# Edge phase: ring of four destination one-hot buffers and alternating scatter one-hot buffers shared by both group streams

A Trainium2 kernel in raw Bass, reviewed for correctness before it was run.

## The reference

~~~python
import numpy as np
import jax
import jax.numpy as jnp
def _softmax(x, axis=-1):
    return jax.nn.softmax(x, axis=axis)
def _gelu(x):
    return jax.nn.gelu(x, approximate=True)
def _silu(x):
    return jax.nn.silu(x)
def _sigmoid(x):
    return jax.nn.sigmoid(x)
def _layernorm(x, axis=-1, eps=1e-05):
    m = jnp.mean(x, axis=axis, keepdims=True)
    v = jnp.var(x, axis=axis, keepdims=True)
    return (x - m) / jnp.sqrt(v + eps)
def _scatter_add(tgt, idx, src, axis=0):
    return tgt.at[idx].add(src)
def _segment_sum(src, seg, n):
    return jax.ops.segment_sum(src, seg, n)
kernel_name = 'mk_gnn_preln_d4_gnn_r16_21765d'
def setup_inputs(seed: int=0):
    np.random.seed(seed)
    _w = jnp.asarray
    def _rec_inputs():
        import jax
        import jax.numpy as jnp
        _gk = jax.random.key(seed)
        x = -0.0003713 + 1 * jax.random.normal(jax.random.fold_in(_gk, 1), (3125, 128), jnp.float32)
        src = jax.random.randint(jax.random.fold_in(_gk, 2), (100000,), 0, 3125, jnp.int32)
        dst = jnp.minimum((3125 * jax.random.uniform(jax.random.fold_in(_gk, 3), (100000,)) ** 2.0).astype(jnp.int32), 49999)
        _o = jnp.argsort(dst, stable=True)
        src = src[_o]
        dst = dst[_o]
        edge_weight = jax.random.uniform(jax.random.fold_in(_gk, 13), (100000,), jnp.float32, 0.0, 1)
        edge_weight1 = -0.000152433 + 0.999798 * jax.random.normal(jax.random.fold_in(_gk, 14), (100000, 1), jnp.float32)
        return (x, src, dst, edge_weight, edge_weight1)
    x, src, dst, edge_weight, edge_weight1 = _rec_inputs()
    def _L0_gnn_setup():
        import jax, jax.numpy as jnp
        import numpy as np
        N = 6250
        E = 40000
        D = 128
        def _weighted_mean_agg(ft, w, src, dst, n_nodes):
            m = ft[src] * w[:, None]
            msum = jax.ops.segment_sum(m, dst, num_segments=n_nodes)
            wsum = jax.ops.segment_sum(w, dst, num_segments=n_nodes)
            safe = jnp.where(wsum > 0, wsum, 1.0)
            return jnp.where((wsum > 0)[:, None], msum / safe[:, None], 0.0)
        key = jax.random.key(seed)
        ks = jax.random.split(key, 10)
        s = 1.0 / np.sqrt(D)
        feat = jax.random.normal(ks[0], (N, D), jnp.float32)
        w = jax.random.uniform(ks[1], (E,), jnp.float32)
        src = jax.random.randint(ks[2], (E,), 0, N, dtype=jnp.int32)
        dst = jax.random.randint(ks[3], (E,), 0, N, dtype=jnp.int32)
        W1 = jax.random.uniform(ks[4], (D, D), jnp.float32, -s, s)
        W2 = jax.random.uniform(ks[5], (D, D), jnp.float32, -s, s)
        sg = 1.0 / np.sqrt(D)
        w_ih = jax.random.uniform(ks[6], (3 * D, 2 * D), jnp.float32, -sg, sg)
        w_hh = jax.random.uniform(ks[7], (3 * D, D), jnp.float32, -sg, sg)
        b_ih = jax.random.uniform(ks[8], (3 * D,), jnp.float32, -sg, sg)
        b_hh = jax.random.uniform(ks[9], (3 * D,), jnp.float32, -sg, sg)
        return {'feat': feat, 'w': w, 'src': src, 'dst': dst, 'W1': W1, 'W2': W2, 'w_ih': w_ih, 'w_hh': w_hh, 'b_ih': b_ih, 'b_hh': b_hh}
    _L0_gnn_all = _L0_gnn_setup()
    _L0_gnn_in = {k: v for k, v in _L0_gnn_all.items() if k in ('W1', 'W2', 'w_ih', 'w_hh', 'b_ih', 'b_hh')}
    del _L0_gnn_all
    def _L1_gnn_setup():
        import jax, jax.numpy as jnp
        import numpy as np
        N = 6250
        E = 200000
        D = 128
        K = 3
        key = jax.random.key(seed)
        k1, k2, k3, k4, k5 = jax.random.split(key, 5)
        x = jax.random.normal(k1, (N, D), dtype=jnp.float32)
        edge_row = jax.random.randint(k2, (E,), 0, N, dtype=jnp.int32)
        edge_col = jax.random.randint(k3, (E,), 0, N, dtype=jnp.int32)
        edge_val = jax.random.uniform(k4, (E,), dtype=jnp.float32)
        alpha_logits = jax.random.normal(k5, (K + 1,), dtype=jnp.float32)
        return {'x': x, 'edge_row': edge_row, 'edge_col': edge_col, 'edge_val': edge_val, 'alpha_logits': alpha_logits}
    _L1_gnn_all = _L1_gnn_setup()
    _L1_gnn_in = {k: v for k, v in _L1_gnn_all.items() if k in ('alpha_logits',)}
    del _L1_gnn_all
    def _L2_gnn_setup():
        import jax, jax.numpy as jnp
        import numpy as np
        H = 2
        C = 128
        K_ORDER = 4
        BETA = 0.5
        def _gcn_conv(x, row, col, deg_inv, n):
            msg = x[row]
            agg = jax.ops.segment_sum(msg, col, num_segments=n)
            return agg * deg_inv[:, None, None]
        def _attn_conv(qs, ks, vs):
            n = qs.shape[0]
            kvs = jnp.einsum('lhm,lhd->hmd', ks, vs)
            qkvs = jnp.einsum('nhm,hmd->nhd', qs, kvs)
            vs_sum = vs.sum(axis=0)
            num = qkvs + vs_sum[None, :, :]
            ks_sum = ks.sum(axis=0)
            qks_sum = jnp.einsum('nhm,hm->nh', qs, ks_sum)[:, :, None]
            den = qks_sum + jnp.asarray(n, qs.dtype)
            return num / den
        key = jax.random.key(seed)
        ks = jax.random.split(key, 8)
        N, E = (6250, 100000)
        x = jax.random.normal(ks[0], (N, C), jnp.float32)
        edge_index = jax.random.randint(ks[1], (2, E), 0, N, jnp.int64)
        s_in = 1.0 / np.sqrt(C)
        s_out = 1.0 / np.sqrt(H * C * (K_ORDER + 1))
        Wq_w = jax.random.normal(ks[2], (C, H * C), jnp.float32) * s_in
        Wq_b = jax.random.normal(ks[3], (H * C,), jnp.float32) * s_in
        Wk_w = jax.random.normal(ks[4], (C, H * C), jnp.float32) * s_in
        Wk_b = jax.random.normal(ks[5], (H * C,), jnp.float32) * s_in
        Wo_w = jax.random.normal(ks[6], (H * C * (K_ORDER + 1), C), jnp.float32) * s_out
        Wo_b = jax.random.normal(ks[7], (C,), jnp.float32) * s_out
        return {'x': x, 'edge_index': edge_index, 'Wq_w': Wq_w, 'Wq_b': Wq_b, 'Wk_w': Wk_w, 'Wk_b': Wk_b, 'Wo_w': Wo_w, 'Wo_b': Wo_b}
    _L2_gnn_all = _L2_gnn_setup()
    _L2_gnn_in = {k: v for k, v in _L2_gnn_all.items() if k in ('Wq_w', 'Wq_b', 'Wk_w', 'Wk_b', 'Wo_w', 'Wo_b')}
    del _L2_gnn_all
    def _L3_gnn_setup():
        import jax, jax.numpy as jnp
        import numpy as np
        N_NODES = 625
        N_EDGES = 40000
        HID = 128
        key = jax.random.key(seed)
        ks = jax.random.split(key, 8)
        h = jax.random.normal(ks[0], (N_NODES, HID), dtype=jnp.float32)
        edge_index = jax.random.randint(ks[1], (2, N_EDGES), 0, N_NODES, dtype=jnp.int64)
        edge_attr = jax.random.normal(ks[2], (N_EDGES, 1), dtype=jnp.float32)
        s1 = 1.0 / np.sqrt(2 * HID + 1)
        s2 = 1.0 / np.sqrt(HID)
        s3 = 1.0 / np.sqrt(2 * HID)
        return {'h': h, 'edge_index': edge_index, 'edge_attr': edge_attr, 'msg_w1': jax.random.normal(ks[3], (2 * HID + 1, HID), dtype=jnp.float32) * s1, 'msg_b1': jnp.zeros((HID,), dtype=jnp.float32), 'msg_w2': jax.random.normal(ks[4], (HID, HID), dtype=jnp.float32) * s2, 'msg_b2': jnp.zeros((HID,), dtype=jnp.float32), 'upd_w1': jax.random.normal(ks[5], (2 * HID, HID), dtype=jnp.float32) * s3, 'upd_b1': jnp.zeros((HID,), dtype=jnp.float32), 'upd_w2': jax.random.normal(ks[6], (HID, HID), dtype=jnp.float32) * s2, 'upd_b2': jnp.zeros((HID,), dtype=jnp.float32)}
    _L3_gnn_all = _L3_gnn_setup()
    _L3_gnn_in = {k: v for k, v in _L3_gnn_all.items() if k in ('msg_w1', 'msg_b1', 'msg_w2', 'msg_b2', 'upd_w1', 'upd_b1', 'upd_w2', 'upd_b2')}
    del _L3_gnn_all
    return {'x': x, 'src': src, 'dst': dst, 'edge_weight': edge_weight, 'edge_weight1': edge_weight1, 'L0_gnn_W1': _L0_gnn_in['W1'], 'L0_gnn_W2': _L0_gnn_in['W2'], 'L0_gnn_w_ih': _L0_gnn_in['w_ih'], 'L0_gnn_w_hh': _L0_gnn_in['w_hh'], 'L0_gnn_b_ih': _L0_gnn_in['b_ih'], 'L0_gnn_b_hh': _L0_gnn_in['b_hh'], 'L1_gnn_alpha_logits': _L1_gnn_in['alpha_logits'], 'L2_gnn_Wq_w': _L2_gnn_in['Wq_w'], 'L2_gnn_Wq_b': _L2_gnn_in['Wq_b'], 'L2_gnn_Wk_w': _L2_gnn_in['Wk_w'], 'L2_gnn_Wk_b': _L2_gnn_in['Wk_b'], 'L2_gnn_Wo_w': _L2_gnn_in['Wo_w'], 'L2_gnn_Wo_b': _L2_gnn_in['Wo_b'], 'L3_gnn_msg_w1': _L3_gnn_in['msg_w1'], 'L3_gnn_msg_b1': _L3_gnn_in['msg_b1'], 'L3_gnn_msg_w2': _L3_gnn_in['msg_w2'], 'L3_gnn_msg_b2': _L3_gnn_in['msg_b2'], 'L3_gnn_upd_w1': _L3_gnn_in['upd_w1'], 'L3_gnn_upd_b1': _L3_gnn_in['upd_b1'], 'L3_gnn_upd_w2': _L3_gnn_in['upd_w2'], 'L3_gnn_upd_b2': _L3_gnn_in['upd_b2']}
def reference(x, src, dst, edge_weight, edge_weight1, L0_gnn_W1, L0_gnn_W2, L0_gnn_w_ih, L0_gnn_w_hh, L0_gnn_b_ih, L0_gnn_b_hh, L1_gnn_alpha_logits, L2_gnn_Wq_w, L2_gnn_Wq_b, L2_gnn_Wk_w, L2_gnn_Wk_b, L2_gnn_Wo_w, L2_gnn_Wo_b, L3_gnn_msg_w1, L3_gnn_msg_b1, L3_gnn_msg_w2, L3_gnn_msg_b2, L3_gnn_upd_w1, L3_gnn_upd_b1, L3_gnn_upd_w2, L3_gnn_upd_b2):
    import jax
    import jax.numpy as jnp
    def _L0_gnn_ref(feat, w, src, dst, W1, W2, w_ih, w_hh, b_ih, b_hh):
        import jax, jax.numpy as jnp
        import numpy as np
        N = 6250
        E = 40000
        D = 128
        def _weighted_mean_agg(ft, w, src, dst, n_nodes):
            m = ft[src] * w[:, None]
            msum = jax.ops.segment_sum(m, dst, num_segments=n_nodes)
            wsum = jax.ops.segment_sum(w, dst, num_segments=n_nodes)
            safe = jnp.where(wsum > 0, wsum, 1.0)
            return jnp.where((wsum > 0)[:, None], msum / safe[:, None], 0.0)
        n = feat.shape[0]
        neigh1 = _weighted_mean_agg(feat, w, src, dst, n)
        neigh2 = _weighted_mean_agg(feat, w, dst, src, n)
        hn = jnp.concatenate([neigh1 @ W1.T, neigh2 @ W2.T], axis=1)
        gi = hn @ w_ih.T + b_ih
        gh = feat @ w_hh.T + b_hh
        i_r, i_z, i_n = jnp.split(gi, 3, axis=1)
        h_r, h_z, h_n = jnp.split(gh, 3, axis=1)
        r = jax.nn.sigmoid(i_r + h_r)
        z = jax.nn.sigmoid(i_z + h_z)
        nn_ = jnp.tanh(i_n + r * h_n)
        return nn_ + z * (feat - nn_)
    def _L1_gnn_ref(x, edge_row, edge_col, edge_val, alpha_logits):
        import jax, jax.numpy as jnp
        import numpy as np
        N = 6250
        E = 200000
        D = 128
        K = 3
        n = x.shape[0]
        alpha = jax.nn.softmax(alpha_logits)
        def spmm(X):
            return jax.ops.segment_sum(edge_val[:, None] * X[edge_col], edge_row, num_segments=n)
        Yk = x
        Y = alpha[0] * Yk
        for k in range(1, alpha.shape[0]):
            Yk = spmm(Yk)
            Y = Y + alpha[k] * Yk
        return Y
    def _L2_gnn_ref(x, edge_index, Wq_w, Wq_b, Wk_w, Wk_b, Wo_w, Wo_b):
        import jax, jax.numpy as jnp
        import numpy as np
        H = 2
        C = 128
        K_ORDER = 4
        BETA = 0.5
        def _gcn_conv(x, row, col, deg_inv, n):
            msg = x[row]
            agg = jax.ops.segment_sum(msg, col, num_segments=n)
            return agg * deg_inv[:, None, None]
        def _attn_conv(qs, ks, vs):
            n = qs.shape[0]
            kvs = jnp.einsum('lhm,lhd->hmd', ks, vs)
            qkvs = jnp.einsum('nhm,hmd->nhd', qs, kvs)
            vs_sum = vs.sum(axis=0)
            num = qkvs + vs_sum[None, :, :]
            ks_sum = ks.sum(axis=0)
            qks_sum = jnp.einsum('nhm,hm->nh', qs, ks_sum)[:, :, None]
            den = qks_sum + jnp.asarray(n, qs.dtype)
            return num / den
        n = x.shape[0]
        row, col = (edge_index[0], edge_index[1])
        deg = jax.ops.segment_sum(jnp.ones(row.shape[0], x.dtype), col, num_segments=n)
        deg_inv = jnp.where(deg > 0, 1.0 / deg, 0.0)
        query = (x @ Wq_w + Wq_b).reshape(n, H, C)
        key = (x @ Wk_w + Wk_b).reshape(n, H, C)
        qs = query / jnp.linalg.norm(query, axis=2, keepdims=True)
        ks = key / jnp.linalg.norm(key, axis=2, keepdims=True)
        x0 = jnp.broadcast_to(x[:, None, :], (n, H, C))
        terms = [x0]
        for _ in range(K_ORDER):
            prev = terms[-1]
            gcn_i = _gcn_conv(prev, row, col, deg_inv, n)
            attn_i = _attn_conv(qs, ks, prev)
            terms.append(BETA * gcn_i + attn_i)
        xcat = jnp.concatenate(terms, axis=-1)
        xcat = xcat.reshape(n, H * C * (K_ORDER + 1))
        return (xcat @ Wo_w + Wo_b) / H
    def _L3_gnn_ref(h, edge_index, edge_attr, msg_w1, msg_b1, msg_w2, msg_b2, upd_w1, upd_b1, upd_w2, upd_b2):
        import jax, jax.numpy as jnp
        import numpy as np
        N_NODES = 625
        N_EDGES = 40000
        HID = 128
        src, dst = (edge_index[0], edge_index[1])
        m_in = jnp.concatenate([h[src], h[dst], edge_attr], axis=1)
        msg = jax.nn.relu(m_in @ msg_w1 + msg_b1) @ msg_w2 + msg_b2
        agg = jax.ops.segment_sum(msg, dst, num_segments=h.shape[0])
        upd_in = jnp.concatenate([h, agg], axis=1)
        upd = jax.nn.relu(upd_in @ upd_w1 + upd_b1) @ upd_w2 + upd_b2
        return h + upd
    edge_index = jnp.stack([src, dst])
    h = jnp.maximum(_layernorm(x, axis=-1), 0.0)
    x = x + _L0_gnn_ref(h, edge_weight, src, dst, L0_gnn_W1, L0_gnn_W2, L0_gnn_w_ih, L0_gnn_w_hh, L0_gnn_b_ih, L0_gnn_b_hh)
    h = jnp.maximum(_layernorm(x, axis=-1), 0.0)
    x = x + _L1_gnn_ref(h, src, dst, edge_weight, L1_gnn_alpha_logits)
    h = jnp.maximum(_layernorm(x, axis=-1), 0.0)
    x = x + _L2_gnn_ref(h, edge_index, L2_gnn_Wq_w, L2_gnn_Wq_b, L2_gnn_Wk_w, L2_gnn_Wk_b, L2_gnn_Wo_w, L2_gnn_Wo_b)
    h = jnp.maximum(_layernorm(x, axis=-1), 0.0)
    x = x + _L3_gnn_ref(h, edge_index, edge_weight1, L3_gnn_msg_w1, L3_gnn_msg_b1, L3_gnn_msg_w2, L3_gnn_msg_b2, L3_gnn_upd_w1, L3_gnn_upd_b1, L3_gnn_upd_w2, L3_gnn_upd_b2)
    return x
_drawn_inputs = setup_inputs
def setup_inputs(seed=0):
    import zlib
    import numpy as np
    out = dict(_drawn_inputs(seed))
    spreads = {'L3_gnn_msg_b1': (0.0, 2.0),
     'L3_gnn_msg_b2': (0.0, 0.8),
     'L3_gnn_upd_b1': (0.0, 2.0),
     'L3_gnn_upd_b2': (0.0, 2.0)}
    factors = {'edge_weight1': 64.0,
     'L0_gnn_b_hh': 3.755,
     'L2_gnn_Wq_w': 64.0,
     'L2_gnn_Wq_b': 64.0,
     'L2_gnn_Wk_w': 64.0,
     'L2_gnn_Wk_b': 64.0,
     'L2_gnn_Wo_w': 25.003,
     'L2_gnn_Wo_b': 64.0,
     'L3_gnn_msg_w1': 2.741}
    for name, (base, spread) in spreads.items():
        noise = np.random.default_rng([zlib.crc32(name.encode()), seed]).standard_normal(out[name].shape)
        drawn = base * np.exp(spread * noise) if base else spread * noise
        out[name] = jnp.asarray(drawn.astype(out[name].dtype))
    for name, factor in factors.items():
        out[name] = (out[name] * factor).astype(out[name].dtype)
    return out
~~~

## The kernel before

This version passed the check below.

Parts that the change does not touch are left out, as marked.

~~~python
import concourse.bass as bass
from concourse import mybir
from contextlib import ExitStack
F32 = mybir.dt.float32
F16 = mybir.dt.float16
BF16 = mybir.dt.bfloat16
I32 = mybir.dt.int32
I16 = mybir.dt.int16
ALU = mybir.AluOpType
ACT = mybir.ActivationFunctionType
AX = mybir.AxisListType
N = 3125
E = 100000
D = 128
B = 125
NB = N // B
WPB = 10
WIN = (12, 13)
NW = NB * WPB
TE = 128
CT = 7
NT = CT * 128
PAD = 4000
FAR = 100000.0
RANGE_BITS = 10
RANGE = 1 << RANGE_BITS
KW = tuple(n * NB for n in WIN)
KEVEN = KW[1] + 1
SPANS = 128
COUNTS_AT = 2 * SPANS
HEADS = 2
ORDER = 4
HOPS = 3
EPS = 1e-5
SORTED = 352
GROUP = 8
ROUNDS = (E // TE + 1 - SORTED + GROUP - 1) // GROUP
AHEAD = 4
LOTS, PER_LOT = 80, 16
MOST_TILES = LOTS * PER_LOT
MOST_GROUPS = MOST_TILES // GROUP
MORE = (MOST_GROUPS - ROUNDS) // 2
DSTS = NB + 1
EMPTY = 127
ROUND = 1.5 * 2 ** 23
BIAS_QK = 4 * D
BIAS_MESSAGE = BIAS_QK + 2 * HEADS * D
BIAS_EDGE = BIAS_MESSAGE + D
CHUNKS = [(c, min(512, N - c)) for c in range(0, N, 512)]
GROUPS = [(g, min(4, NB - g)) for g in range(0, NB, 4)]
class Counter:
    def __init__(self, eng):
        self.eng = eng
        self.reg = eng.alloc_register()
        eng.reg_mov(self.reg, 0)
    def next(self):
        self.eng.reg_add(self.reg, self.reg, 1)
        return self.eng.snap(self.reg)
# ... lines 59 to 65 left out
class Phase:
# ... lines 67 to 72 left out
    def __exit__(self, *a):
        done = self.ctx.__exit__(*a)
        self.used.extend(self.sems)
        if len(self.used) > 80:
            self.nc.clear_and_free_semaphores(list(self.used))
            self.nc.all_engine_barrier()
            self.used.clear()
        return done
    def sb(self, name, shape, dt=F32):
        return self.ctx.enter_context(self.nc.sbuf_tensor(f"{self.name}_{name}", shape, dt))
    def ps(self, name="ps"):
        return self.ctx.enter_context(self.nc.psum_tensor(f"{self.name}_{name}", [128, 8, 512], F32))
    def sem(self, name):
        sem = self.nc.alloc_semaphore(f"{self.name}_{name}")
        self.sems.append(sem)
        return sem
def bc(ap, n):
    return ap.unsqueeze(2).to_broadcast([ap.shape[0], ap.shape[1], n])
SPLIT = ((0, 112), (112, B))
LANDED = 16 * len(SPLIT)
# ... lines 93 to 97 left out
def setup_phase(nc, g, dr, io):
    with Phase(nc, "setup") as ph:
# ... lines 100 to 140 left out
        STEP = 2.0 ** -17
        ROUND = 1.5 * 2 ** 23
        CONST = 11
        full = E // TE
        rows, tail = full - 128 * (CT - 1), E - full * TE
        def pair(k):
            return ps[:, 2 * k:2 * k + 2, :].rearrange("p a k -> p (a k)")[:, 0:NT]
        def place(k, c):
            return ps[:, 2 * k + c // 4, (c % 4) * 128:(c % 4) * 128 + 128]
        @block.sync
# ... lines 151 to 174 left out
        def _(pool):
# ... lines 176 to 187 left out
            PAIR = sum(WIN)
# ... lines 189 to 331 left out
def edge_groups(g, ph):
    ends = g.ends
    s_ends = ph.sem("ends")
    ROUND = 1.5 * 2 ** 23
# ... lines 336 to 343 left out
class bias_rows:
    def __init__(self, g, io, w, ph, work):
        self.g, self.io, self.w = g, io, w
        n = g.bias_rows.shape[1]
# ... lines 348 to 370 left out
class Norm:
    SQUARES = 18
    SCALED = 10
# ... lines 374 to 416 left out
PAIR, QUAD, SHARED = 2, 4, 3
ROWS_KEPT = 5
SLOT_OF = [2, 1] * 4 + [4, 0, 1, 2, 0, 1, 2, 3] * 2 + [4]
# ... lines 420 to 475 left out
class Ring:
    def __init__(self, eng, depth):
# ... lines 478 to 480 left out
        eng.reg_mov(self.turn, 0)
    def next(self):
        self.eng.reg_add(self.turn, self.turn, 1)
        n = self.eng.snap(self.turn)
        self.eng.reg_mov(self.place, n & (self.depth - 1))
        return n, self.eng.snap(self.place, min_val=0, max_val=self.depth - 1)
class Places:
    LANES, SCALED, KEYS, OWN, SIZE = 0, 256, 512, 840, 1024
# ... lines 489 to 498 left out
def build_phase(nc, g, dr, io, w):
    with Phase(nc, "build") as ph:
        SLOTS, DEPTH = 12, 4
        RING = 10
# ... lines 503 to 531 left out
        NG = len(GROUPS)
        MOVES = [[2, 6], [0, 1, 3, 4, 5]]
        OF = [len(m) for m in MOVES]
        N1_UP_TO = [0, 4, 7, 10, 13, 16, 19, 22, 25, 25]
        SUM_AT = (2, 4, 6, 8, 9)
        PAIRS = 4
# ... lines 538 to 540 left out
        def count_bank(j, parity):
            return 2 + (j + 2 * (parity or 0)) % 4
        def in_psum(bank, j):
            return ps[:, bank, 0:KW[j % 2]].rearrange("p (k h) -> p h k", h=NB)
        def in_block(tile, j):
            at = (j // 2) * sum(WIN) + (j % 2) * WIN[0]
            return tile[:, :, at:at + WIN[j % 2]]
        def place_of(q, place, at):
            return 5 * q + place if at is None else RING + place - 1
        def before(d, j, parity, back):
# ... lines 551 to 571 left out
        def _(v):
            spans = Spans(v, g, Ring(v, DEPTH))
            v.tensor_scalar(minus[:], g.ident[:], -1.0, None, ALU.mult).then_inc(s_minus, 1)
            def one(q, e):
                def tile(place, t, n, r):
                    at = bass.ds(t, 1)
                    s = place_of(q, place, r)
                    v.wait_ge(s_free[s], n)
                    v.tensor_scalar(places[s].wide(r, Places.LANES), g.key_id[:, 0:128], g.lane[:, at], g.one_w3[:, at],
                                    ALU.is_equal, ALU.mult).then_inc(s_lanes[s], 1)
                    v.tensor_scalar(places[s].keys(r, KW[q] + q), g.key_id[:, 0:KW[q] + q], g.key[:, at],
                                    g.win_base[:, q, bass.ds(e, 1)], ALU.subtract, ALU.is_equal).then_inc(s_keys[s], 1)
                return tile
            def row_sums(f, parity, i):
# ... lines 586 to 588 left out
                if i == 4:
                    last.then_inc(s_sum, 1)
            def low(w, j, parity):
                v.wait_ge(s_high, w + 1)
# ... lines 593 to 615 left out
            for i in MOVES[0]:
                move(v, v.tensor_copy, NB - 1, SLOT_OF[NB - 1], earlier(NB - 1) * LANDED + 1, 0, i)
            v.wait_ge(s_sum, NB + 1)
            v.tensor_reduce(g.wsum_src[:], rowsum[:].rearrange("p f h -> p h f"), AX.X, ALU.add)
        @block.scalar
        def _(a):
            spans = Spans(a, g, Ring(a, DEPTH))
            def one(q):
                def tile(place, t, n, r):
                    s = place_of(q, place, r)
                    a.wait_ge(s_lanes[s], n)
                    a.wait_ge(s_free[s], n)
                    a.activation(places[s].wide(r, Places.SCALED), places[s].narrow(r, Places.LANES, 1), ACT.Copy,
                                 scale=g.w12[:, bass.ds(t, 1)]).then_inc(s_scaled[s], 1)
                return tile
            def out_of_psum(w, j, parity, d, pair):
                a.wait_ge(s_opened, w + 2)
                if j == 0 and d is not None:
                    a.wait_ge(s_cntout[parity], (pair + 1 - parity) * (2 * LANDED) + 1)
                    a.wait_ge(s_n1, d)
                    a.wait_ge(s_sum, d)
                a.activation(in_block(cnt[parity][0], j), in_psum(count_bank(j, parity), j), ACT.Copy,
                             accum_out=g.winsum[:, bass.ds(w, 1)]).then_inc(s_high, 1)
                a.activation(in_block(adj[parity], j), in_psum(weight_bank(j), j), ACT.Copy).then_inc(s_weight, 1)
            def low(w, j, parity):
# ... lines 641 to 669 left out
        def _(pe):
            counts = Counts(pe, g, Ring(pe, DEPTH))
            pe.wait_ge(s_minus, 1)
            def one(j, parity):
                def tile(place, n, r):
                    s, first = place_of(j % 2, place, r), place == 0
                    moving = places[s].keys(r, KW[j % 2])
# ... lines 677 to 684 left out
                    for i in range(2):
                        last = pe.matmul(ps[:, weight_bank(j), 0:KW[j % 2]], places[s].narrow(r, Places.SCALED, i), moving,
                                         start=False, stop=False, skip_group_check=True)
                    last.then_inc(s_free[s], 1)
                return tile
            def rest(w, j, parity):
# ... lines 691 to 763 left out
def program(nc, io, out):
    ctx = ExitStack()
    Phase.used.clear()
    with ctx:
        def sb(name, shape, dt=F32):
            return ctx.enter_context(nc.sbuf_tensor(name, shape, dt))
        g, dr, w = Obj(), Obj(), Obj()
        dr.cnt = nc.dram_tensor("cnt_panels", (2, NB, B, N), BF16, kind="Internal").ap()
        dr.adj_t = nc.dram_tensor("adj_rows", (NB, B, N), F32, kind="Internal").ap()
        dr.dst_rows = nc.dram_tensor("dst_rows", (NT * 128,), I16, kind="Internal").ap()
        dr.ea_rows = nc.dram_tensor("ea_rows", (9, NT * 128), BF16, kind="Internal").ap()
        dr.table = nc.dram_tensor("src_table", (N, D), F32, kind="Internal").ap()
        dr.slots = nc.dram_tensor("slots", (MOST_TILES * 128, 2), F32, kind="Internal").ap()
        dr.slot_lane = nc.dram_tensor("slot_lanes", (MOST_TILES * 128,), I16, kind="Internal").ap()
        dr.slot_dst = nc.dram_tensor("slot_dst", (MOST_TILES * 128,), I16, kind="Internal").ap()
        dr.slot_ea = nc.dram_tensor("slot_ea", (MOST_TILES * 128,), F32, kind="Internal").ap()
        dr.sources = nc.dram_tensor("tile_sources", (MOST_TILES,), I32, kind="Internal").ap()
        dr.ranges = nc.dram_tensor("group_ranges", (MOST_GROUPS, 2), I32, kind="Internal").ap()
# ... lines 782 to 796 left out
        with ExitStack() as gates:
            def sb_gates(name, shape, dt=F32):
                return gates.enter_context(nc.sbuf_tensor(name, shape, dt))
# ... lines 800 to 808 left out
            g.s_stored = [nc.alloc_semaphore(f"stored{i}") for i in range(ROWS_KEPT)]
            g.ends = sb_gates("ends", [1, 2, NT // GROUP])
            with ExitStack() as building:
                def sb_build(name, shape, dt=F32):
                    return building.enter_context(nc.sbuf_tensor(name, shape, dt))
# ... lines 814 to 823 left out
        attention_and_messages(nc, g, dr, io, out)
def transposed(pe, ps, bank, in_, ident, blocks, sem):
    for j, b in enumerate(blocks):
        last = pe.transpose(ps[:, bank, j * B:(j + 1) * B], in_(b), ident[0:B, 0:B])
# ... lines 828 to 836 left out
class EdgeSort:
    BANK = 7
    AFTER = {4: 0, 9: 1, 11: 2, 13: 3}
    def __init__(self, ph, g, dr, io, y_t, ps):
        J = SORTED
# ... lines 842 to 871 left out
    def sync(self, sp):
        J = SORTED
# ... lines 874 to 928 left out
    def vector(self, v):
# ... lines 930 to 986 left out
        def mask(s):
            if s >= 3:
                v.wait_ge(self.s_put, s - 2)
            v.tensor_scalar(self.mask[s % 3], self.key, float(s), None, ALU.is_equal).then_inc(self.s_mask, 1)
        def count(s):
            v.wait_ge(self.s_mask, s + 1)
# ... lines 993 to 995 left out
            v.tensor_tensor_scan(self.cum[s % 2], self.moved[s % 2], self.mask[s % 3], self.start[:, s:s + 1],
                                 ALU.add, ALU.add).then_inc(self.s_cum, 1)
        def place(s):
            if s:
                v.wait_ge(self.s_put, s)
# ... lines 1001 to 1036 left out
def propagation_phase(nc, g, dr, io, w, y):
    R, PER = ROWS_KEPT, 5
    PASSES = 1 + HOPS
    UP = list(range(NB))
    NG = len(GROUPS)
    ROWS = [UP if h % 2 else UP[::-1] for h in range(PASSES)]
    LAST = [list(range(NG))[::-1] if h % 2 else list(range(NG)) for h in range(PASSES)]
    SPARE = 7
    BATCHES = NB // PER
    GATE_BANKS = (SPARE, 0, 1, 2)
    OF = [(NG + 1) // 2, NG // 2]
    JOBS = [("w", i) for i in range(3)] + [("h", i) for i in range(NG)] + [("m", i) for i in range(2)]
    JOBS += [("n", i) for i in range(NG)] + [("r", i) for i in range(NG)]
    BY = [i % 2 if kind in "nr" else 0 for kind, i in JOBS]
    NTH = [sum(e == BY[j] for e in BY[:j + 1]) for j in range(len(JOBS))]
    with Phase(nc, "prop") as ph:
# ... lines 1053 to 1119 left out
        def _(pe):
# ... lines 1121 to 1161 left out
            for h in range(PASSES):
                for at, row in enumerate(ROWS[h]):
# ... lines 1164 to 1173 left out
                    for c in order:
# ... lines 1175 to 1183 left out
                        if at == NB - 1:
                            last.then_inc(s_sum, 1)
                    if at < NB - 1:
                        last.then_inc(s_used[slot], 1)
# ... lines 1188 to 1220 left out
        def moved_back(eng, copy, h, part):
# ... lines 1222 to 1229 left out
            for at, i in enumerate(mine):
                b0, n = GROUPS[LAST[h][i]]
                eng.wait_ge(s_sum, h * NG + i + 1)
                copy(y_t[:, b0 * B:(b0 + n) * B], ps[:, LAST[h][i], 0:n * B]).then_inc(s_tc[part], 1)
                if at >= 2:
# ... lines 1235 to 1278 left out
        def _(v):
# ... lines 1280 to 1289 left out
            v.sem_inc(s_rs, 1)
            v.tensor_tensor(g.n1[:, :, 0:D], g.n1[:, :, 0:D], bc(w.r_dst[:], D), ALU.mult).then_inc(s_n1, 1)
            do(v.tensor_reduce(w.sums[:, 0:1], w.alpha[:], AX.X, ALU.max))
            v.tensor_scalar(w.alpha[:], w.alpha[:], w.sums[:, 0:1], None, ALU.subtract).then_inc(s_al, 1)
# ... lines 1294 to 1300 left out
            for i in range(NG):
                b0, n = GROUPS[i]
                at = slice(b0 * B, (b0 + n) * B)
                v.wait_ge(s_sum, i + 1)
                v.tensor_tensor(y_t[:, at], ps[:, i, 0:n * B], r_row[:, at], ALU.mult).then_inc(s_n2, 1)
            for s in range(NB + 6):
                if s < NB:
# ... lines 1308 to 1312 left out
                    do(v.tensor_tensor(t[:, at, :], rz[:, at, 0:D], ps[0:B, bank, 3 * D:4 * D], ALU.mult))
                    v.tensor_tensor(t[:, at, :], t[:, at, :], ps[0:B, bank, 0:D], ALU.add).then_inc(s_t, 1)
                i, step = (s - 1) // PER - 1, (s - 1) % PER
                if s < 1 or i < 0:
# ... lines 1317 to 1344 left out
def query_key_phase(nc, g, io, a2):
    with Phase(nc, "qk") as ph:
        W = HEADS * D
        TB, QB, BANKS, RING = 4, 6, 4, 6
# ... lines 1349 to 1394 left out
        def _(pe):
# ... lines 1396 to 1418 left out
            for b in range(NB):
                if b % 4 == 0:
                    moved(pe, b // 4)
                if b >= BANKS:
                    pe.wait_ge(s_free, b - BANKS + 1)
                for i in range(2):
                    at = slice(i * W, (i + 1) * W)
# ... lines 1426 to 1461 left out
        def _(v):
# ... lines 1463 to 1482 left out
            for b in range(NB):
# ... lines 1484 to 1489 left out
                for i, out in enumerate((q[:, b % RING, :], a2.ks[:, b, :])):
                    last = v.tensor_tensor(out.rearrange("p (h k) -> p h k", h=HEADS),
                                           ps[0:B, b % BANKS, i * W:(i + 1) * W].rearrange("p (h k) -> p h k", h=HEADS),
                                           bc(inv[:, b, i * HEADS:(i + 1) * HEADS], D), ALU.mult)
                    last.then_inc(s_unit if i == 0 else s_free, 1)
                if b >= 6 and b % 2 == 0:
                    move_queries((b - 6) // 2)
            for p in range((NB - 5) // 2, len(pairs)):
                move_queries(p)
def orders_phase(nc, g, dr, io, a2, a3):
    K = ORDER
    W = HEADS * D
    R, BANKS, RING = 5, 4, 4
    AT, TR, PR, KV = 4, 5, 6, 7
    LATE = [j + 2 if j <= 18 else 21 if j <= 20 else 22 if j <= 22 else 23 for j in range(NB)]
    ATTN = [list(range(NB))] + [LATE] * (K - 1)
    TAKEN = [[max(at[j], j) for j in range(NB)] for at in ATTN]
    GROUPS_OF = [[[j] for j in range(NB)]] + [[[j] for j in range(19)] + [[19, 20], [21, 22], [23], [24]]] * (K - 2)
    TURN = [[TAKEN[k][js[-1]] + 1 for js in GROUPS_OF[k]] for k in range(K - 1)]
    NG = len(GROUPS)
# ... lines 1510 to 1513 left out
    TURNED = NG + len(turned_to)
    SLOT_OF = []
    for k in range(K):
        SLOT_OF += [(k, c) for c in range(NB + (2 if k == K - 2 else 0))]
    NS = len(SLOT_OF)
    START = [SLOT_OF.index((k, 0)) for k in range(K)]
# ... lines 1520 to 1530 left out
    ROW = [0, 1, 1, 0]
    HW = [D + 1] + [D] * (K - 1)
    def cols(k):
        return slice(D, W + 1) if k == 0 else slice(0, D) if k == K - 1 else slice(0, W)
    with Phase(nc, "orders") as ph:
# ... lines 1536 to 1581 left out
        ENDS = GROUPS_OF[K - 2]
        END = START[K - 1]
# ... lines 1584 to 1587 left out
        STORED = [(0, 10), (10, 19), (19, 23), (23, 24), (24, NB)]
# ... lines 1589 to 1612 left out
        LOT = 8
        block = ph.ctx.enter_context(nc.Block())
        PER = 5
        CUTS = NB // PER
# ... lines 1617 to 1647 left out
        def _(pe):
# ... lines 1649 to 1677 left out
            def product(k, j):
# ... lines 1679 to 1681 left out
                with pe.Fori(0, nparts):
                    pe.reg_add(landed, landed, LANDED)
                    here = pe.snap(landed)
                    pe.wait_ge(s_in[i], here)
                    for b in range(NB):
                        if j == 0 and (k or b % PER == 0):
# ... lines 1688 to 1696 left out
            def turn(k, n):
                js = GROUPS_OF[k][n]
                G = turned_to[k, n]
# ... lines 1700 to 1715 left out
            def project(k, n):
                G = turned_to[k, n]
# ... lines 1718 to 1828 left out
        def _(a):
# ... lines 1830 to 1882 left out
            for s in range(max(end_at) + 1):
# ... lines 1884 to 1897 left out
                for k, n in turn_at[s]:
                    G = turned_to[k, n]
# ... lines 1900 to 1906 left out
                for i, (k, j) in enumerate(attn_at[s]):
                    G = k * NB + j
# ... lines 1909 to 1933 left out
                for p in (1, 2):
                    for k, j in taken_at[s]:
                        if k < K - 2:
                            G = k * NB + j
                            a.wait_ge(s_left[p - 1], CUTS + G + 1)
                            part(p, k, j, x_out[k][:, j, p, 0:W], rest[G % 2])
                    for k, n in proj_at[s]:
                        if k == K - 2:
                            for j in GROUPS_OF[k][n]:
                                G = k * NB + j
# ... lines 1944 to 1993 left out
        def _(v):
# ... lines 1995 to 2049 left out
            def take(k, j):
                G = k * NB + j
                bank, mine = G % BANKS, tr[G % RING]
                inv = a2.half_inv[:, j:j + 1]
                if j % R == 0:
                    v.reg_add(used, used, nparts)
                v.wait_ge(s_used[j % R], v.snap(used))
                if k == 0:
                    deg = ps[0:B, bank, W:W + 1]
# ... lines 2059 to 2075 left out
                if G + BANKS < K * NB:
                    v.wait_ge(s_t, G + 1)
                    v.memset(ps[0:B, bank, 0:W + 1], 0.0).then_inc(s_open, 1)
            def add_projection(k, n):
                wide = 2 if k == K - 2 else 1
# ... lines 2081 to 2086 left out
            def left(p, k, j, in_, wide):
                G = k * NB + j
# ... lines 2089 to 2154 left out
                    sums(last_turn[s] + 1)
                if c == ROW[sk] and sk:
                    row_out(sk)
def edge_phase(nc, g, dr, a3):
    GT = GROUP
    W = GT * 128
    SUMS, GATHERED = 4, 1
    with Phase(nc, "edge") as ph:
        rows = ph.sb("rows", [128, AHEAD, GT, D])
        work = ph.sb("work", [128, PER_LOT * 128 * 2])
        raw = work[0:LOTS, :].rearrange("p (c k w) -> p c k w", k=128, w=2)
        act = [work[:, s * GT * D:(s + 1) * GT * D].rearrange("p (t k) -> p t k", k=D) for s in range(2)]
        hot = [work[:, 2 * GT * D + s * GT * B:2 * GT * D + (s + 1) * GT * B] for s in range(2)]
        hot_t = [ph.sb(f"hot_t{s}", [B, W], BF16) for s in range(2)]
        both_s = ph.sb("hot_s", [128, 2 * W])
        hot_s = [both_s[0:B + 1, s * W:(s + 1) * W] for s in range(2)]
        dst_row = [ph.sb(f"dst_row{s}", [B, W], I16) for s in range(2)]
        src_row = [ph.sb(f"src_row{s}", [B, W], I16) for s in range(2)]
        ea_row = ph.sb("ea_row", [9, W], BF16)
        lane_id = ph.sb("lane_id", [128, B])
        lane = ph.sb("lane", [128, 1])
        lane16 = ph.sb("lane16", [LOTS, PER_LOT, 128], I16)
        dst16 = ph.sb("dst16", [LOTS, PER_LOT, 128], I16)
        ea = both_s[0:LOTS, :].rearrange("p (c k) -> p c k", k=128)
        tile_block = ph.sb("tile_block", [LOTS, 2, PER_LOT])
        tile_source = ph.sb("tile_source", [LOTS, PER_LOT], I32)
        ends = ph.sb("ends", [LOTS, 2, 2])
        limits = ph.sb("limits", [LOTS, 2, 2], I32)
        dcol = ph.sb("dcol", [128, MOST_TILES])
        ranges = ph.sb("ranges", [1, 2 * (ROUNDS + MORE), 2], I32)
        sources = ph.sb("sources", [1, MOST_TILES], I32)
        ps = ph.ps()
        s_lane = ph.sem("lane")
        s_rows = [ph.sem(f"rows{i}") for i in range(2)]
        s_landed = ph.sem("landed")
        s_dst = [ph.sem(f"dst{s}") for s in range(2)]
        s_src = [ph.sem(f"src{s}") for s in range(2)]
        s_ea = [ph.sem(f"ea{s}") for s in range(2)]
        s_hot_s = [ph.sem(f"hot_s{s}") for s in range(2)]
        s_hot_t = [ph.sem(f"hot_t{s}") for s in range(2)]
        s_free = [ph.sem(f"free{s}") for s in range(2)]
        s_pre = [ph.sem(f"pre{s}") for s in range(2)]
        s_act = [ph.sem(f"act{s}") for s in range(2)]
        s_joined = ph.sem("joined")
        s_hot = ph.sem("hot")
        s_sum = ph.sem("sum")
        s_added = ph.sem("added")
        s_tick = ph.sem("tick")
        s_raw = ph.sem("raw")
        s_lanes = ph.sem("lanes")
        s_dst16 = ph.sem("dst16")
        s_dstf = ph.sem("dstf")
        s_ea_out = ph.sem("ea_out")
# ... lines 2208 to 2227 left out
        def _(sp):
# ... lines 2229 to 2231 left out
            def load_gathered(s, n):
                sp.dma_start(dst_row[s][:], dst_in[bass.ds(n, 1), :].to_broadcast([B, W])).then_inc(s_dst[s], 16)
                sp.dma_start(ea_row[:], ea_in[:, bass.ds(n, 1), :].rearrange("i a k -> i (a k)")).then_inc(s_ea[s], 16)
            def load_sorted(s, n):
                sp.dma_start(src_row[s][:], lane_of[bass.ds(n, 1), :].to_broadcast([B, W])).then_inc(s_src[s], 16)
                sp.dma_start(hot_s[s][B:B + 1, :], ea_of[bass.ds(n, 1), :]).then_inc(s_ea[s], 16)
                sp.dma_start(dst_row[s][:], dst_of[bass.ds(n, 1), :].to_broadcast([B, W])).then_inc(s_dst[s], 16)
            sp.dma_start(raw, dr.slots.rearrange("(q c k) w -> q c k w", q=LOTS, k=128)).then_inc(s_raw, 16)
            more = sp.value_load(g.rounds[0:1, 0:1], min_val=1, max_val=MORE)
# ... lines 2241 to 2256 left out
            with sp.Fori(0, ROUNDS) as r:
                sp.wait_ge(s_pre[0], sp.snap(r + 1))
                sp.sem_inc(s_tick, 1)
                load_sorted(0, r)
                sp.wait_ge(s_pre[1], sp.snap(r + 1))
                sp.sem_inc(s_tick, 1)
                load_gathered(1, r)
            with sp.Fori(0, more) as r:
                for s in range(2):
                    sp.wait_ge(s_pre[s], sp.snap(r + (ROUNDS + 1)))
                    sp.sem_inc(s_tick, 1)
                    load_sorted(s, sp.snap(r * 2 + (ROUNDS + s)))
        @block.gpsimd
        def _(pool):
# ... lines 2271 to 2274 left out
            def landed(r):
                pool.wait_ge(s_rows[r % 2], (r // 2 + 1) * (16 * GT))
                pool.sem_inc(s_landed, 1)
            for r in range(ROUNDS):
# ... lines 2279 to 2289 left out
        def _(v):
# ... lines 2291 to 2293 left out
            v.memset(a3.agg_t[:], 0.0).then_inc(s_added, 1)
            v.tensor_copy(mixed(1), g.groups[:, SORTED // GT:SORTED // GT + ROUNDS, :]).then_inc(s_gathered, 1)
            v.wait_ge(s_raw, 16)
            do(v.tensor_reduce(blocks, words[:, :, :, 0], AX.X, ALU.max))
# ... lines 2298 to 2300 left out
            do(v.tensor_scalar(scaled, blocks, -128.0, None, ALU.mult))
            v.tensor_tensor(lane16[:], words[:, :, :, 0], bc(scaled, 128), ALU.add).then_inc(s_lanes, 1)
            v.wait_ge(s_dst16, 1)
            for n in range(PER_LOT // GT):
# ... lines 2305 to 2307 left out
            v.wait_ge(s_dstf, 1)
            for n in range(PER_LOT // GT):
                last = v.tensor_reduce(ends[:, n, 1:2], raw[:, n * GT:(n + 1) * GT, :, 0], AX.XY, ALU.max)
            do(last)
            do(v.tensor_scalar(ends[:], ends[:], 1.0 / B, 0.5 / B - 0.5, ALU.mult, ALU.add))
            do(v.tensor_scalar(ends[:], ends[:], ROUND, ROUND, ALU.add, ALU.subtract))
            do(v.tensor_tensor(ends[:, :, 0], ends[:, :, 0], ends[:, :, 1], ALU.min))
            do(v.tensor_scalar(ends[:, :, 1], ends[:, :, 1], 1.0, None, ALU.add))
            v.tensor_copy(limits[:], ends[:]).then_inc(s_limits, 1)
            tables_ready(v)
            v.wait_ge(s_lane, 2)
            v.wait_ge(s_dcol, 3)
            regs = [[v.alloc_register(name=f"range{s}{k}") for k in range(2)] for s in range(2)]
            more = v.value_load(g.rounds[0:1, 0:1], min_val=1, max_val=MORE)
            made = [Counter(v) for s in range(2)]
            added = Counter(v)
            before = v.alloc_register(name="block_before")
            v.reg_mov(before, 0)
            def add_sums(n):
                v.wait_ge(s_sum, n + 1)
                v.wait_ge(s_added, n)
                at = a3.agg_t[:, bass.ds(v.snap(before, min_val=0, max_val=NB - 1) * B, B)]
                bank = v.snap(v.snap(n + 1) & 1, min_val=0, max_val=1)
                v.tensor_tensor(at, at, ps[:, bass.ds(bank + SUMS, 1), 0:B].rearrange("p a k -> p (a k)"),
                                ALU.add).then_inc(s_added, 1)
            def join(r):
                here = v.snap(r & (AHEAD - 1), min_val=0, max_val=AHEAD - 1)
                v.wait_ge(s_pre[GATHERED], r + 2)
                v.wait_ge(s_landed, r + 1)
                v.tensor_tensor(act[GATHERED].rearrange("p t k -> p (t k)"),
                                ps[:, 2 * GATHERED:2 * GATHERED + 2, :].rearrange("p b k -> p (b k)"),
                                rows[:, bass.ds(here, 1), :, :].rearrange("p o a k -> p (o a k)"),
                                ALU.add).then_inc(s_joined, 1)
            def turned(r, s, wide, joined=None):
                load_range(v, regs, r, s)
                if wide or s != GATHERED:
                    v.wait_ge(s_src[s], r * 16 + (16 if s != GATHERED else 16 - 16 * ROUNDS))
                    v.tensor_scalar(hot_s[s][0:B, :], src_row[s][:], lane[0:B, :], None, ALU.is_equal).then_inc(s_hot_s[s], 1)
                if joined is not None:
                    join(joined)
                lo, end = limits_of(v, regs, s)
                with v.Fori(lo, end) as d:
                    n = made[s].next()
                    v.wait_ge(s_dst[s], r * 16 + 16)
                    v.wait_ge(s_free[s], n)
                    v.tensor_scalar(hot_t[s][:], dst_row[s][:], g.block_base[0:B, bass.ds(d, 1)], lane[0:B, :],
                                    ALU.add, ALU.is_equal).then_inc(s_hot_t[s], 1)
            def sums(r, s, wide):
                lo, end = limits_of(v, regs, s)
                if s != GATHERED and not wide:
                    cols = dcol[:, bass.ds(r * GT, GT)]
                elif wide:
                    cols = dcol[:, bass.ds(r * (2 * GT) + (s - ROUNDS) * GT, GT)]
                else:
                    cols = g.dst[:, bass.ds(r * GT + SORTED, GT)]
                with v.Fori(lo, end) as d:
                    n = added.next()
                    v.wait_ge(s_sum, n + 1)
                    v.scalar_tensor_tensor(hot[s].rearrange("p (t k) -> p t k", k=B), bc(cols, B),
                                           g.block_base[:, bass.ds(d, 1)], lane_id[:].unsqueeze(1).to_broadcast([128, GT, B]),
                                           ALU.add, ALU.is_equal).then_inc(s_hot, 1)
                    add_sums(n)
                    v.reg_mov(before, d)
            def round_of(r, wide, last):
                turned(r, 1, wide)
                sums(r, 0, wide)
                if not last:
                    turned(r + 1, 0, wide, None if wide else r)
                sums(r, 1, wide)
            turned(0, 0, False)
            with v.Fori(0, ROUNDS) as r:
                round_of(r, False, False)
            with v.Fori(ROUNDS, v.snap(more + (ROUNDS - 1))) as r:
                round_of(r, True, False)
            round_of(v.snap(more + (ROUNDS - 1)), True, True)
            add_sums(added.next())
        @block.tensor
        def _(pe):
            pe.wait_ge(s_dstf, 1)
            for c in range(PER_LOT):
                last = pe.transpose(ps[:, c // 6, c % 6 * LOTS:(c % 6 + 1) * LOTS], raw[:, c, :, 0], g.ident[0:LOTS, 0:LOTS])
                if c % 6 == 5 or c == PER_LOT - 1:
                    last.then_inc(s_turned, 1)
            tables_ready(pe)
            regs = [[pe.alloc_register(name=f"range{s}{k}") for k in range(2)] for s in range(2)]
            tiles = [pe.alloc_register(name=f"source{i}") for i in range(GT)]
            more = pe.value_load(g.rounds[0:1, 0:1], min_val=1, max_val=MORE)
            used = [Counter(pe) for s in range(2)]
            summed = Counter(pe)
            pe.sem_inc(s_sum, 2)
            for s in range(2):
                pe.sem_inc(s_free[s], 1)
                pe.sem_inc(s_pre[s], 1)
                pe.sem_inc(s_act[s], 1)
            pe.wait_ge(s_dcol, 3)
            def place(s, i):
                return ps[:, 2 * s + i // 4, i % 4 * 128:(i % 4 + 1) * 128]
            def inputs(r, s, wide):
                load_range(pe, regs, r, s)
                if wide or s != GATHERED:
                    group = r if not wide else r * 2 + (s - ROUNDS)
                    for i in range(0, GT, 4):
                        pe.load(tiles[i:i + 4], sources[0:1, bass.ds(group * GT + i, 4)])
                lo, end = limits_of(pe, regs, s)
                sorted_group = wide or s != GATHERED
# ... lines 2413 to 2419 left out
                if sorted_group:
                    at = [pe.snap(reg, min_val=0, max_val=NB - 1) for reg in tiles]
                pe.wait_ge(s_act[s], r + 1)
                pe.wait_ge(s_ea[s], r * 16 + 16)
                if sorted_group:
                    pe.wait_ge(s_hot_s[s], r + (1 if s != GATHERED else 1 - ROUNDS))
                    for i in range(GT - 1):
                        source(i)
                else:
                    for i in range(GT - 1):
                        edge_value(i)
                with pe.Fori(lo, end) as d:
                    n = used[s].next()
                    pe.wait_ge(s_hot_t[s], n)
                    for i in range(GT):
                        for p in range(3):
                            last = pe.matmul(place(s, i), hot_t[s][:, i * 128:(i + 1) * 128],
                                             a3.q_parts[:, bass.ds(d, 1), p, :].rearrange("p a k -> p (a k)"),
                                             start=False, stop=False, skip_group_check=True)
                    last.then_inc(s_free[s], 1)
                if sorted_group:
                    last = source(GT - 1)
                else:
                    last = edge_value(GT - 1)
                last.then_inc(s_pre[s], 1)
            def sums(r, s):
                lo, end = limits_of(pe, regs, s)
                with pe.Fori(lo, end):
                    n = summed.next()
                    pe.wait_ge(s_act[s], r + 2)
                    bank = ps[:, bass.ds(pe.snap(n & 1, min_val=0, max_val=1) + SUMS, 1), 0:B].rearrange("p a k -> p (a k)")
                    pe.wait_ge(s_added, n)
                    pe.wait_ge(s_hot, n)
                    for i in range(GT):
                        last = pe.matmul(bank, act[s][:, i, :], hot[s][:, i * B:(i + 1) * B], start=i == 0, stop=i == GT - 1)
                    last.then_inc(s_sum, 1)
            def round_of(r, wide, last):
                inputs(r, 1, wide)
                sums(r, 0)
                if not last:
                    inputs(r + 1, 0, wide)
                sums(r, 1)
            inputs(0, 0, False)
            with pe.Fori(0, ROUNDS) as r:
                round_of(r, False, False)
            with pe.Fori(ROUNDS, pe.snap(more + (ROUNDS - 1))) as r:
                round_of(r, True, False)
            round_of(pe.snap(more + (ROUNDS - 1)), True, True)
        @block.scalar
        def _(a):
# ... lines 2470 to 2478 left out
            def taken(r, s):
                a.wait_ge(s_pre[s], a.snap(r + 2))
                a.activation(act[s], ps[:, 2 * s:2 * s + 2, :].rearrange("p b (t k) -> p (b t) k", k=D),
                             ACT.Relu).then_inc(s_act[s], 1)
            with a.Fori(0, ROUNDS) as r:
                taken(r, 0)
                a.wait_ge(s_joined, a.snap(r + 1))
                a.activation(act[GATHERED], act[GATHERED], ACT.Relu).then_inc(s_act[GATHERED], 1)
            with a.Fori(ROUNDS, a.snap(more + ROUNDS)) as r:
                for s in range(2):
                    taken(r, s)
def update_phase(nc, g, a3, out):
    with Phase(nc, "upd") as ph:
# ... lines 2492 to 2500 left out
        NG = len(GROUPS)
# ... lines 2502 to 2549 left out
def gate_and_propagation(nc, g, dr, io, w):
    with ExitStack() as ctx:
        def sb(name, shape, dt=F32):
            return ctx.enter_context(nc.sbuf_tensor(name, shape, dt))
# ... lines 2554 to 2560 left out
def attention_and_messages(nc, g, dr, io, out):
    with ExitStack() as messages:
        def sb_messages(name, shape, dt=F32):
            return messages.enter_context(nc.sbuf_tensor(name, shape, dt))
        WIDE = HEADS * D + 1
# ... lines 2566 to 2586 left out
        with ExitStack() as ctx:
            def sb(name, shape, dt=F32):
                return ctx.enter_context(nc.sbuf_tensor(name, shape, dt))
# ... lines 2590 to 2606 left out
_INS = {'x': 'x', 'src': 'src', 'dst': 'dst', 'edge_weight': 'w', 'edge_weight1': 'ea', 'L0_gnn_W1': 'W1',
# ... lines 2608 to 2612 left out
def kernel(**inputs):
# ... lines 2614 to 2618 left out
    for name, short in _INS.items():
# ... lines 2620 to 2623 left out
        io[short] = nc.dram_tensor(name + "_dram", a.shape, mybir.dt.from_np(a.dtype), kind="ExternalInput").ap()
    out = nc.dram_tensor("out_dram", (N, D), F32, kind="ExternalOutput").ap()
# ... lines 2626 to 2629 left out
~~~

## The change

The edge phase builds destination one-hot matrices on the vector engine for the tensor engine to gather with (`hot_t`) and to scatter with (`hot`). The change replaces the one buffer per stream with a shared ring of four `hot_t` slots, chosen by a running count, and a pair of `hot` buffers chosen by the parity of a second running count. The vector engine can then prepare one-hots several block trips ahead, and write the next scatter matrix while the tensor engine still multiplies with the previous one. One semaphore pair, `s_hot_t` and `s_free`, replaces two, and the wait before a `hot` write is loosened by one.

~~~diff
--- before.py
+++ after.py
@@ -2163,10 +2163,10 @@
         rows = ph.sb("rows", [128, AHEAD, GT, D])
         work = ph.sb("work", [128, PER_LOT * 128 * 2])
         raw = work[0:LOTS, :].rearrange("p (c k w) -> p c k w", k=128, w=2)
         act = [work[:, s * GT * D:(s + 1) * GT * D].rearrange("p (t k) -> p t k", k=D) for s in range(2)]
-        hot = [work[:, 2 * GT * D + s * GT * B:2 * GT * D + (s + 1) * GT * B] for s in range(2)]
-        hot_t = [ph.sb(f"hot_t{s}", [B, W], BF16) for s in range(2)]
+        hot = work[:, 2 * GT * D:2 * GT * D + 2 * GT * B].rearrange("p (a k) -> p a k", a=2)
+        hot_t = ph.sb("hot_t", [B, 4, W], BF16)
         both_s = ph.sb("hot_s", [128, 2 * W])
         hot_s = [both_s[0:B + 1, s * W:(s + 1) * W] for s in range(2)]
         dst_row = [ph.sb(f"dst_row{s}", [B, W], I16) for s in range(2)]
         src_row = [ph.sb(f"src_row{s}", [B, W], I16) for s in range(2)]
@@ -2190,10 +2190,10 @@
         s_dst = [ph.sem(f"dst{s}") for s in range(2)]
         s_src = [ph.sem(f"src{s}") for s in range(2)]
         s_ea = [ph.sem(f"ea{s}") for s in range(2)]
         s_hot_s = [ph.sem(f"hot_s{s}") for s in range(2)]
-        s_hot_t = [ph.sem(f"hot_t{s}") for s in range(2)]
-        s_free = [ph.sem(f"free{s}") for s in range(2)]
+        s_hot_t = ph.sem("hot_t")
+        s_free = ph.sem("free")
         s_pre = [ph.sem(f"pre{s}") for s in range(2)]
         s_act = [ph.sem(f"act{s}") for s in range(2)]
         s_joined = ph.sem("joined")
         s_hot = ph.sem("hot")
@@ -2318,9 +2318,9 @@
             v.wait_ge(s_lane, 2)
             v.wait_ge(s_dcol, 3)
             regs = [[v.alloc_register(name=f"range{s}{k}") for k in range(2)] for s in range(2)]
             more = v.value_load(g.rounds[0:1, 0:1], min_val=1, max_val=MORE)
-            made = [Counter(v) for s in range(2)]
+            made = Counter(v)
             added = Counter(v)
             before = v.alloc_register(name="block_before")
             v.reg_mov(before, 0)
             def add_sums(n):
@@ -2346,13 +2346,15 @@
                 if joined is not None:
                     join(joined)
                 lo, end = limits_of(v, regs, s)
                 with v.Fori(lo, end) as d:
-                    n = made[s].next()
+                    n = made.next()
+                    at = v.snap(n & 3, min_val=0, max_val=3)
                     v.wait_ge(s_dst[s], r * 16 + 16)
-                    v.wait_ge(s_free[s], n)
-                    v.tensor_scalar(hot_t[s][:], dst_row[s][:], g.block_base[0:B, bass.ds(d, 1)], lane[0:B, :],
-                                    ALU.add, ALU.is_equal).then_inc(s_hot_t[s], 1)
+                    v.wait_ge(s_free, n)
+                    v.tensor_scalar(hot_t[:, bass.ds(at, 1), :].rearrange("p a k -> p (a k)"), dst_row[s][:],
+                                    g.block_base[0:B, bass.ds(d, 1)], lane[0:B, :],
+                                    ALU.add, ALU.is_equal).then_inc(s_hot_t, 1)
             def sums(r, s, wide):
                 lo, end = limits_of(v, regs, s)
                 if s != GATHERED and not wide:
                     cols = dcol[:, bass.ds(r * GT, GT)]
@@ -2361,10 +2363,11 @@
                 else:
                     cols = g.dst[:, bass.ds(r * GT + SORTED, GT)]
                 with v.Fori(lo, end) as d:
                     n = added.next()
-                    v.wait_ge(s_sum, n + 1)
-                    v.scalar_tensor_tensor(hot[s].rearrange("p (t k) -> p t k", k=B), bc(cols, B),
+                    side = v.snap(n & 1, min_val=0, max_val=1)
+                    v.wait_ge(s_sum, n)
+                    v.scalar_tensor_tensor(hot[:, bass.ds(side, 1), :].rearrange("p a (t k) -> p (a t) k", k=B), bc(cols, B),
                                            g.block_base[:, bass.ds(d, 1)], lane_id[:].unsqueeze(1).to_broadcast([128, GT, B]),
                                            ALU.add, ALU.is_equal).then_inc(s_hot, 1)
                     add_sums(n)
                     v.reg_mov(before, d)
@@ -2391,13 +2394,13 @@
             tables_ready(pe)
             regs = [[pe.alloc_register(name=f"range{s}{k}") for k in range(2)] for s in range(2)]
             tiles = [pe.alloc_register(name=f"source{i}") for i in range(GT)]
             more = pe.value_load(g.rounds[0:1, 0:1], min_val=1, max_val=MORE)
-            used = [Counter(pe) for s in range(2)]
+            used = Counter(pe)
             summed = Counter(pe)
             pe.sem_inc(s_sum, 2)
             for s in range(2):
-                pe.sem_inc(s_free[s], 1)
+                pe.sem_inc(s_free, 2)
                 pe.sem_inc(s_pre[s], 1)
                 pe.sem_inc(s_act[s], 1)
             pe.wait_ge(s_dcol, 3)
             def place(s, i):
@@ -2428,16 +2431,18 @@
                 else:
                     for i in range(GT - 1):
                         edge_value(i)
                 with pe.Fori(lo, end) as d:
-                    n = used[s].next()
-                    pe.wait_ge(s_hot_t[s], n)
+                    n = used.next()
+                    here = pe.snap(n & 3, min_val=0, max_val=3)
+                    pe.wait_ge(s_hot_t, n)
                     for i in range(GT):
                         for p in range(3):
-                            last = pe.matmul(place(s, i), hot_t[s][:, i * 128:(i + 1) * 128],
+                            last = pe.matmul(place(s, i), hot_t[:, bass.ds(here, 1), i * 128:(i + 1) * 128]
+                                             .rearrange("p a k -> p (a k)"),
                                              a3.q_parts[:, bass.ds(d, 1), p, :].rearrange("p a k -> p (a k)"),
                                              start=False, stop=False, skip_group_check=True)
-                    last.then_inc(s_free[s], 1)
+                    last.then_inc(s_free, 1)
                 if sorted_group:
                     last = source(GT - 1)
                 else:
                     last = edge_value(GT - 1)
@@ -2446,13 +2451,16 @@
                 lo, end = limits_of(pe, regs, s)
                 with pe.Fori(lo, end):
                     n = summed.next()
                     pe.wait_ge(s_act[s], r + 2)
-                    bank = ps[:, bass.ds(pe.snap(n & 1, min_val=0, max_val=1) + SUMS, 1), 0:B].rearrange("p a k -> p (a k)")
+                    side = pe.snap(n & 1, min_val=0, max_val=1)
+                    bank = ps[:, bass.ds(side + SUMS, 1), 0:B].rearrange("p a k -> p (a k)")
                     pe.wait_ge(s_added, n)
                     pe.wait_ge(s_hot, n)
                     for i in range(GT):
-                        last = pe.matmul(bank, act[s][:, i, :], hot[s][:, i * B:(i + 1) * B], start=i == 0, stop=i == GT - 1)
+                        last = pe.matmul(bank, act[s][:, i, :],
+                                         hot[:, bass.ds(side, 1), i * B:(i + 1) * B].rearrange("p a k -> p (a k)"),
+                                         start=i == 0, stop=i == GT - 1)
                     last.then_inc(s_sum, 1)
             def round_of(r, wide, last):
                 inputs(r, 1, wide)
                 sums(r, 0)
~~~

## The check

The check is the build for the chip, then a run in the instruction-level simulator with its race detector on. The run must end, and the outputs must be finite and agree with the reference within bounds. The ways it can end:

A. it passes
B. a data race: two accesses to the same memory (SBUF, PSUM or DRAM) that nothing orders, a PSUM bank conflict among them
C. a semaphore race: a wait that different increments can meet, or an increment or clear that is not ordered with a wait and can change what the wait sees
D. deadlock or hang: instructions wait on each other for ever, whether the build finds the cycle, the simulator stops, or the run times out
E. NaN or inf turns up in an output or on the way
F. wrong values: finite, but they differ from the reference by more than the check allows
G. a read of memory that was never written or still holds another tile's data, or an access out of bounds
H. the build refuses the kernel: no space, an operand or instruction that the hardware rules do not allow, or a check of the builder such as low-precision accumulation
I. the chip stops the program with an error

## The review, before the run

**Order of production and use.** A shared ring is valid only if both engines walk it in the same order.
- The vector engine runs `turned(0, 0)`, then per round `turned(r, 1)`, `sums(r, 0)`, `turned(r + 1, 0)`, `sums(r, 1)`.
- The tensor engine runs `inputs(0, 0)`, then `inputs(r, 1)`, `sums(r, 0)`, `inputs(r + 1, 0)`, `sums(r, 1)`.
- Both loop over `limits_of` the same ranges, so `made` and `used` number the same items, as do `added` and `summed`.

**`hot_t`, four slots.** `pe.sem_inc(s_free, 2)` stands inside `for s in range(2)`, so `s_free` starts at 4.
- Fill n waits for `s_free >= n`. Fills 1 to 4 are free. Fill 5 takes slot 1 and needs value 5, which is the completion of use 1, the previous user of slot 1.
- The use waits for `s_hot_t >= n`, and only the vector engine increments it.
- `last.then_inc(s_free, 1)` sits on the last of 24 matmuls, which complete in order. The ring is safe.

**`hot`, two sides.** `s_sum` starts at 2 and becomes 2+k after product k.
- `v.wait_ge(s_sum, n)` therefore means product n-2 is done. That product was the last reader of side `n & 1`, so the looser wait is exactly enough.
- The tensor engine takes `side` from `summed`, which equals `added`, and waits for `s_hot >= n`.

**PSUM banks 4 and 5.** `add_sums(n)` still waits for `s_sum >= n + 1`, so product n-1 is complete, and reads bank `(n + 1) & 1`. Product n writes the other bank after `s_added >= n`, meaning `add_sums(n-1)` has finished reading it. The loosened wait did not guard this pair. The final `add_sums` asks for total+2, which is reached.

**Row buffers.** `dst_row[s]` is reloaded after `s_pre[s]`. That follows every `s_hot_t` wait of the group, so all vector reads are over. Rows `0:B` of `hot_s` are rewritten only after `s_src`, whose load, like the load of row `B`, also waits for `s_pre`. `act[s]` is rewritten after `s_pre[s]`, which the in-order tensor queue places after `sums(r-1, s)`. None of these relied on the old `s_free[s]`.

**Aliasing with `raw`.** `hot` covers columns 2048 to 4048 of the 4096 in `work`, as before, but trip 1 now writes the upper side first. Those columns held `raw` lots c = 11 to 15, which the last two transpose batches read. `v.wait_ge(s_dcol, 3)` comes after all three batches. The vector engine's own reads of `raw` end in `do(last)`. The copy of the edge values out of `raw` is not shown. Before the change, both halves were already written after the same preamble.

**Deadlock.** Each wait names an item earlier in the common order. A fill blocked on `s_free` needs a use four items back, and the `hot` and `s_added` values on the way to it were produced earlier by the vector engine. More than four trips in one group only throttles.

**Semaphore races.** `s_free` and `s_sum` are incremented only by the tensor engine, start values first. `s_hot` and `s_hot_t` are incremented only by the vector engine. Two semaphores fewer could move the `len(self.used) > 80` clearing, but that branch is a complete clear and barrier whenever it runs.

**Shapes and operands.** `"p a (t k) -> p (a t) k"` gives [128, 8, 125], and the `hot_t` slice gives [125, 128]. Register-held offsets on output and scalars together already occur in the build phase's `places[s].keys(r, ...)` instruction. A matmul with both operands at register offsets occurs there too. Index bounds 0..3 and 0..1 match the buffers. Dtypes and arithmetic are unchanged, and every slot is fully written before use.

**Least trusted place.** `hot_t` grows from 4 KiB to 8 KiB per partition. The visible edge-phase tensors come to about 80,000 bytes. The persistent tensors are partly hidden; about 208 KiB is usable by the Trainium skill's SBUF page. The eight extra dynamic weight addresses also add register pressure on the tensor engine. Neither looks likely to overflow, but neither can be fully counted from the shown code.

Chances: A 82, B 4, C 2, D 2, E 1, F 2, G 1, H 5, I 1.

Forecast: A

## The result

The version passed the check. It also gave the right result on a Trainium2 chip.

## Why

The passing check and the right result on a Trainium2 chip show that the version holds for the inputs that were run. The reasons below come from reading the printed code. No variant with a part left out was run.

**Common order.** A shared ring needs both engines to walk the same sequence.
- The vector engine runs `turned(0, 0, False)`, then per round `turned(r, 1, wide)`, `sums(r, 0, wide)`, `turned(r + 1, 0, ...)`, `sums(r, 1, wide)`.
- The tensor engine runs `inputs` and `sums` in the same pattern.
- So `made` and `used` number the same items, and so do `added` and `summed`, if both `limits_of` calls give equal ranges. Those bodies are not printed.
- Slip (not run): keeping one counter per stream over the shared ring. Each stream's first fill would then pick slot 1.

**`hot_t`, four slots.**
- `pe.sem_inc(s_free, 2)` runs twice, so the start value is 4.
- Fill n waits for `s_free >= n`, which means use n-4 is complete. That use was the last reader of slot `n & 3`.
- Use n waits for `s_hot_t >= n`.
- The release sits on the last matmul of the item.
- Slip (not run): `sem_inc(s_free, 3)`. Fill 5 could then overwrite slot 1 while use 1 still reads it.

**`hot`, two sides.**
- `s_sum` starts at 2 and stands at 2+k after product k.
- `v.wait_ge(s_sum, n)` therefore means product n-2 is complete, and that was the last reader of side `n & 1`.
- The loosened wait and the parity index belong together.
- Slip (not run): keeping `hot[s]` with the loosened wait. Two trips in one group would share a buffer, and trip n could write it while product n-1 reads it.

**PSUM sums banks.**
- `add_sums(n)` keeps `v.wait_ge(s_sum, n + 1)`, so product n-1 is complete before its bank `(n + 1) & 1` is read.
- Product n writes the other bank after `pe.wait_ge(s_added, n)`, which means `add_sums(n-1)` has finished reading that bank.
- Slip (not run): loosening the wait in `add_sums` as well. The vector engine could then read a bank that product n-1 is still writing.

**No cycle.**
- A fill held on `s_free` needs use n-4, which stands earlier in the common order.
- The `hot` writes, `add_sums` calls and, through `s_act`, the `join` that any product before that use waits for are ones that the vector engine has already passed. A group of more than four trips slows the vector engine and does not block it.

**Row buffers.** `dst_row[s]` is reloaded only after `s_pre[s]`. The tensor engine reaches that increment after every `s_hot_t` wait of the group, so all reads of the old row are over.

**Space.** `hot_t` grows from 4 KiB to 8 KiB per partition. The build accepted it.

**Not settled.**
- The evidence does not show whether any group took four or more trips, so it does not show whether the ring was ever filled by one group.
- It does not show how much SBUF or how many registers were left.
- It does not show whether the change made the kernel faster.
- The order from the tensor engine's last read of `raw` to the first `hot` write appears to run through `s_dcol`, whose producer is not printed. The copy of the edge values out of `raw` is not printed either.

## On a chip

A simulator pass leaves open what the chip itself does; the Trainium skill's PSUM page says that colliding accesses to one bank and quadrant raise an error and spoil data instead of stalling. Here the version also gave the right result on a Trainium2 chip, which answers this for that run; other inputs, and so other block ranges per group, were not run.

## The review in hindsight

The forecast was right. The deciding step was counting start values: "`pe.sem_inc(s_free, 2)` stands inside `for s in range(2)`, so `s_free` starts at 4", followed by naming the exact earlier reader that each wait covers. The same count for `s_sum` showed that "the looser wait is exactly enough" for two sides. The review also saw that the loosened wait could have been guarding the PSUM banks, and closed that with the stricter wait kept in `add_sums`.

One step is firmer than its basis. "A matmul with both operands at register offsets occurs there too" is part of its operand argument, and it rests on `places[s].keys` and `places[s].narrow`, whose bodies are not printed. The call sites make it likely, and the accepted build now covers the new operands. The SBUF space was left as a doubt with a 5 percent chance for H, which was fair for tensors that could not all be counted.

## What to carry to other kernels

When per-stream buffers are merged into one ring, check first that producer and consumer visit all items in one common order, then that the semaphore's start value, set against the number each fill waits for, lets no more fills through unreleased than there are slots. When a wait is loosened by one, list everything the old wait protected. Here it guarded `hot`, whose two sides now alternate with the count, while the PSUM banks kept their own stricter wait. Work out for each wait which earlier reader it proves finished, and compare that with the last reader of the slot about to be written.
